# A change to a kernel

A Trainium2 kernel in raw Bass. Each change is traced through the code before it is run; then its result is given, and at the end why.

## The inputs

The reference program's inputs, by name, type and shape:

~~~text
x: float32 [12500, 128]
src: int32 [200000]
dst: int32 [200000]
edge_attr_64: float32 [200000, 64]
edge_weight: float32 [200000]
L0_gnn_weight: float32 [128, 128]
L0_gnn_weight_edge: float32 [64, 128]
L0_gnn_bias: float32 [128]
L1_gnn_W: float32 [128, 128]
L1_gnn_b: float32 [128]
~~~

## The kernel

This version passes the check below. Parts that the changes do not touch are left out, as marked.

~~~python
import concourse.bass as bass
from concourse import mybir
from contextlib import ExitStack
def gnn_two_layers(nc, x, src, dst, edge_attr, edge_w, w0, w0_edge, b0, w1, b1, out, h_tab, g_tab):
    f32 = mybir.dt.float32
    i32 = mybir.dt.int32
    ALU = mybir.AluOpType
    ACT = mybir.ActivationFunctionType
    AX = mybir.AxisListType
    P = 128
    N, D = x.shape
    E = src.shape[0]
    DE = edge_attr.shape[1]
    K = 4
    CH = K * P
    NC = E // CH
    TAIL = E - NC * CH
    TP = TAIL // K
    assert TP * K == TAIL and 0 < TP < P
    NCH = NC + 1
    U = 6
    IT = NC // U
    assert IT * U == NC
    EF = 3
    LEAD = 5
    TW = NCH + LEAD - 1
    DX = DE + 2
    NB = -(-N // P)
    NT = N - (NB - 1) * P
    NP = (NB + 1) * P
    G = 7
    NG = NB // G
    assert NG * G == NB
    G4 = 4
    B = 2 * G
    NBT = NB // B
    NM = IT + 1
    PAD = 64
    assert all((t * 147) >> 10 == t // G for t in range(NB + 1))
    RG = NC // P
    RR = NC - RG * P
    EPS = 1e-5
    ctx = ExitStack()
    with ctx:
        def sb(name, shape, dt=f32):
            return ctx.enter_context(nc.sbuf_tensor(name, shape, dt))
        def sem(name):
            return ctx.enter_context(nc.semaphore(name))
        agg = sb("agg", [P, 2, NP])
        xs = sb("xs", [P, NB, D])
        dst_tab = sb("dst_tab", [P, K, TW])
        src_tab = sb("src_tab", [P, K, TW])
        w_tab = sb("w_tab", [P, K, TW])
        ring = sb("ring", [P, U, K * D])
        ef = sb("ef", [P, EF, K * DE])
        es = sb("es", [P, EF, K, DX])
        SS = sb("SS", [P, 3, K, P])
        S = SS[:, 0:2]
        SX = SS[:, 2]
        xrel = sb("xrel", [P, K])
        idx = sb("idx", [P, U, K], i32)
# ... lines 62 to 65 left out
        wew = sb("wew", [P, D])
# ... lines 67 to 80 left out
        mn, mx, packed = pre[:, 0:5], pre[:, 5:10], pre[:, 10:15]
        span, extra = pre[:, 15:20].bitcast(i32), pre[:, 20:25].bitcast(i32)
        iota_i = pre[:, P:2 * P].bitcast(i32)
# ... lines 84 to 90 left out
        stats0 = ln[:, 0:6 * NB].rearrange("p (b s) -> p b s", s=6)
        v0, r0, q0, u0, scale0, shift0 = (ln[:, (6 + n) * NB:(7 + n) * NB] for n in range(6))
        RL = 5 * CH
        assert 4 * RL <= NP and RL <= U * K * D
        rows_di = agg[:, 1, 0:RL].bitcast(i32).rearrange("p (g e) -> p g e", g=5)
        rows_si = agg[:, 1, RL:2 * RL].bitcast(i32).rearrange("p (g e) -> p g e", g=5)
        rows_d = agg[:, 1, 2 * RL:3 * RL].rearrange("p (g e) -> p g e", g=5)
        rows_s = agg[:, 1, 3 * RL:4 * RL].rearrange("p (g e) -> p g e", g=5)
        rows_w = ring[:, :, :].rearrange("p u e -> p (u e)")[:, 0:RL].rearrange("p (g e) -> p g e", g=5)
        hbuf = agg[:, 0, 0:NB * P].rearrange("p (b d) -> p b d", d=D)
        bank = [ctx.enter_context(nc.psum_tensor(f"bank{i}", [P, 512], f32)) for i in range(8)]
        iota = bank[7][:, 0:P]
        win = [bank[0], bank[1]]
        winx = bank[2]
        tr = [bank[3], bank[4]]
        gt = [bank[5], bank[6]]
        ZB = [0, 0, 0, 1, 1, 2, 2]
        def z(j):
            at = j - ZB.index(ZB[j])
            return bank[3 + ZB[j]][:, at * D:(at + 1) * D]
        def z_last(j):
            return max(m for m in range(G) if ZB[m] == ZB[j]) + 1
        degs = bank[6][:, 0:2 * G].rearrange("p (g j) -> p g j", j=2)
        x_in = [sem(f"x_in{g}") for g in range(NBT)]
        rows_zero = sem("rows_zero")
        x_zero = sem("x_zero")
        rows_in = sem("rows_in")
        consts_in = sem("consts_in")
        ident_ok = sem("ident_ok")
        iota_ok = sem("iota_ok")
        pads_ok = sem("pads_ok")
        iota_ps = sem("iota_ps")
        rows_f = sem("rows_f")
        meta_t = sem("meta_t")
        tab_t = sem("tab_t")
        tab_ok = sem("tab_ok")
        dchain = sem("dchain")
        var_ok = sem("var_ok")
        sqrt_ok = sem("sqrt_ok")
        affine_ok = sem("affine_ok")
        h_ready = sem("h_ready")
        h_out = sem("h_out")
        agg_zero = sem("agg_zero")
        we_t = sem("we_t")
        we_tc = sem("we_tc")
# ... lines 136 to 138 left out
        ef_in = [sem(f"ef_in{i}") for i in range(EF)]
        es_ready = sem("es_ready")
        class Layer:
            def __init__(self, n):
                self.idx_ready = sem(f"idx_ready{n}")
                self.opened = sem(f"opened{n}")
                self.got = [sem(f"got{n}_{u}") for u in range(U)]
                self.s_ready = sem(f"s_ready{n}")
                self.win_ready = sem(f"win_ready{n}")
                self.added = sem(f"added{n}")
                self.xrel_ok = sem(f"xrel_ok{n}")
                self.sx_ready = sem(f"sx_ready{n}")
                self.winx_ready = sem(f"winx_ready{n}")
                self.addedx = sem(f"addedx{n}")
        L0, L1 = Layer(0), Layer(1)
        rows_s_ok = sem("rows_s_ok")
        rows_d_ok = sem("rows_d_ok")
        mn_ok = sem("mn_ok")
        st_ok = sem("st_ok")
# ... lines 158 to 177 left out
        out_ok = sem("out_ok")
        out_done = sem("out_done")
        block = ctx.enter_context(nc.Block())
        def loop(eng, n, body, first=1):
            for i in range(first):
                body(i)
            with eng.Fori(first, n) as i:
                body(i)
        def ge(eng, s, val):
            if not (isinstance(val, int) and val <= 0):
                eng.wait_ge(s, val)
        def node_groups(eng, i, grp, work):
            if isinstance(i, int) and i == 0:
                return
            n = eng.value_load(final[0:1, bass.ds(i, 1)], min_val=0, max_val=NG)
            with eng.If(n > 0):
                with eng.Fori(0, n):
                    work()
                    eng.reg_add(grp, grp, 1)
            with eng.Else():
                pass
        xg = x[0:(NB - 1) * P, :].rearrange("(b p) d -> p b d", p=P)
        og = out[0:(NB - 1) * P, :].rearrange("(b p) d -> p b d", p=P)
        hg = h_tab.rearrange("(b p) d -> p b d", p=P)
        gg = g_tab.rearrange("(b p) d -> p b d", p=P)
        @block.sync
        def _(sp):
            sp.wait_ge(rows_zero, 3)
            for i, (rows, a) in enumerate(((rows_si, src), (rows_di, dst), (rows_w, edge_w))):
                sp.dma_start(rows[:, 0:RG, :], a[0:RG * P * CH].rearrange("(g c e) -> c g e", g=RG, c=P)
                             ).then_inc(rows_in, 16)
                sp.dma_start(rows[0:RR, RG, :], a[RG * P * CH:NC * CH].rearrange("(c e) -> c e", c=RR)
                             ).then_inc(rows_in, 16)
                sp.dma_start(rows[0:1, RG + 1, 0:TAIL], a[NC * CH:E].rearrange("(c e) -> c e", c=1)
                             ).then_inc(rows_in, 16)
                sp.dma_start(rows[0:1, RG + 1, TAIL:CH], a[E - CH + TAIL:E].rearrange("(c e) -> c e", c=1)
                             ).then_inc(rows_in, 16)
            for g in range(NBT):
                lo, hi = g * B, min((g + 1) * B, NB - 1)
                sp.dma_start(xs[:, lo:hi, :], xg[:, lo:hi, :]).then_inc(x_in[g], 16)
            sp.wait_ge(x_zero, 1)
            sp.dma_start(xs[0:NT, NB - 1, :], x[(NB - 1) * P:N, :]).then_inc(x_in[NBT - 1], 16)
            sp.dma_start(w0_sb[:, :], w0).then_inc(consts_in, 16)
            sp.dma_start(w1_sb[:, :], w1).then_inc(consts_in, 16)
            sp.dma_start(we_sb, w0_edge).then_inc(consts_in, 16)
            sp.dma_start(b0_sb[:, :], b0.partition_broadcast(P)).then_inc(consts_in, 16)
            sp.dma_start(b1_sb[:, :], b1.partition_broadcast(P)).then_inc(consts_in, 16)
            for g in range(NBT):
                sp.wait_ge(h_ready, (g + 1) * B)
                sp.dma_start(hg[:, g * B:(g + 1) * B, :], hbuf[:, g * B:(g + 1) * B, :]).then_inc(h_out, 16)
            def ef_load(c, u):
                ge(sp, es_ready, 2 * (c - EF + 1))
                sp.dma_start(ef[:, u % EF, :], edge_attr[bass.ds(c * CH, CH), :]
                             .rearrange("(p k) d -> p (k d)", k=K)).then_inc(ef_in[u % EF], 16)
            loop(sp, IT, lambda i: [ef_load(i * U + u, u) for u in range(U)])
            sp.wait_ge(es_ready, 2 * (NC - EF + 1))
            sp.dma_start(ef[0:TP, 0, :], edge_attr[NC * CH:E, :].rearrange("(p k) d -> p (k d)", k=K)
                         ).then_inc(ef_in[0], 16)
            with sp.Fori(0, NG - 1) as g:
                sp.wait_ge(out_ok, (g + 1) * G)
                sp.dma_start(og[:, bass.ds(g * G, G), :], xs[:, bass.ds(g * G, G), :]).then_inc(out_done, 16)
            sp.wait_ge(out_ok, NB)
            sp.dma_start(og[:, NB - G:NB - 1, :], xs[:, NB - G:NB - 1, :]).then_inc(out_done, 16)
            sp.dma_start(out[(NB - 1) * P:N, :], xs[0:NT, NB - 1, :]).then_inc(out_done, 16)
            sp.wait_ge(out_done, (NG + 1) * 16)
        @block.gpsimd
        def _(pool):
            pool.memset(xs[:, NB - 1, :], 0.0).then_inc(x_zero, 1)
            for rows in (rows_si, rows_di, rows_w):
                pool.memset(rows[:, RG:RG + 2, :], 0).then_inc(rows_zero, 1)
            pool.memset(ident[:, :], 0.0).then_inc(ident_ok, 1)
            pool.wait_ge(ident_ok, 1)
            pool.affine_select(out=ident[:, :], in_=ident[:, :], compare_op=ALU.not_equal, fill=1.0,
                               base=0, pattern=[[-1, P]], channel_multiplier=1).then_inc(ident_ok, 1)
            pool.iota(iota_i, pattern=[[1, P]], base=0, channel_multiplier=0).then_inc(iota_ok, 1)
            pool.memset(es[:, :, :, :], 1.0).then_inc(es_ones, 1)
            for tab in (dst_tab, src_tab, w_tab):
                pool.memset(tab[:, :, NCH:TW], 0.0).then_inc(pads_ok, 1)
            pool.memset(wew[:, :], 0.0).then_inc(pads_ok, 1)
            pool.memset(pick[:, :], 0.0).then_inc(pick_ok, 1)
            pool.wait_ge(pick_ok, 1)
            pool.affine_select(out=pick[:, :], in_=pick[:, :], compare_op=ALU.not_equal, fill=1.0,
                               base=-DE, pattern=[[-1, 2]], channel_multiplier=1).then_inc(pick_ok, 1)
            pool.wait_ge(mn_ok, 1)
            for g in range(5):
                pool.tensor_scalar(rows_d[:, g, :], rows_d[:, g, :], mn[:, g:g + 1], None, ALU.subtract
                                   ).then_inc(rows_d_ok, 1)
            pool.wait_ge(tab_t, 3 * K)
            pool.memset(agg[:, 1, :], 0.0).then_inc(agg_zero, 1)
            def gathers(L, table, c, u, rows, added):
                pool.wait_ge(L.idx_ready, c + 1)
                ge(pool, L.added, added * (c - U + 1))
                pool.sem_inc(L.opened, 1)
                for k in range(K):
                    pool.indirect_dma_start(
                        ring[0:rows, u, k * D:(k + 1) * D], None, table[:, :],
                        bass.IndirectOffsetOnAxis(ap=idx[0:rows, u, k:k + 1], axis=0),
                    ).then_inc(L.got[u], 16)
            for L, table, done, added in ((L0, h_tab, [(h_out, 16 * NBT)], 2),
                                          (L1, g_tab, [(g_out, 16 * NG)], 1)):
                for s, n in done:
                    pool.wait_ge(s, n)
                loop(pool, IT, lambda i: [gathers(L, table, i * U + u, u, P, added) for u in range(U)])
                gathers(L, table, NC, 0, TP, added)
        @block.scalar
        def _(act):
            def norm_rows(g):
                act.wait_ge(affine_ok, g + 1)
                with act.Fori(g * B, (g + 1) * B) as b:
                    act.activation(hbuf[:, bass.ds(b, 1), :], xs[:, bass.ds(b, 1), :], ACT.Relu,
                                   bias=shift0[:, bass.ds(b, 1)], scale=scale0[:, bass.ds(b, 1)]
                                   ).then_inc(h_ready, 1)
            act.wait_ge(pads_ok, 4)
            for n in range(3 * K):
                act.wait_ge(tab_t, n + 1)
                tab = (src_tab, dst_tab, w_tab)[n // K]
                act.activation(tab[:, n % K, 0:NCH], tr[n % 2][:, 0:NCH], ACT.Copy).then_inc(tab_ok, 1)
            for g in range(NBT):
                act.wait_ge(var_ok, g + 1)
                act.activation(q0[:, g * B:(g + 1) * B], v0[:, g * B:(g + 1) * B], ACT.Sqrt).then_inc(sqrt_ok, 1)
                if g > 0:
                    norm_rows(g - 1)
            norm_rows(NBT - 1)
            act.wait_ge(we_t, 1)
            act.activation(weT, gt[0][:, 0:DE], ACT.Copy).then_inc(we_tc, 1)
            act.wait_ge(wew_t, 1)
            act.activation(wew[0:DE, :], gt[1][0:DE, 0:D], ACT.Copy).then_inc(wew_ok, 1)
            def stage_idx(L, c, u):
                s = u % U
                act.activation(idx[:, s, :], src_tab[:, :, bass.ds(c, 1)].rearrange("p k o -> p (k o)"),
                               ACT.Copy).then_inc(L.idx_ready, 1)
            def step(L, i, u):
                c = i * U + u
                if L is L0:
                    ge(act, L0.added, 2 * (c - EF + 1))
                    act.wait_ge(ef_in[u % EF], 16 * (i * (U // EF) + u // EF + 1))
                    act.activation(es[:, u % EF, :, 0:DE], ef[:, u % EF, :].rearrange("p (k d) -> p k d", k=K),
                                   ACT.Copy).then_inc(es_ready, 1)
                    act.activation(es[:, u % EF, :, DE + 1:DX], w_tab[:, :, bass.ds(c, 1)], ACT.Copy
                                   ).then_inc(es_ready, 1)
                before = u + LEAD - U
                if before >= 0:
                    act.wait_ge(L.got[before], 16 * K * (i + 1))
                elif not (isinstance(i, int) and i == 0):
                    act.wait_ge(L.got[before + U], 16 * K * i)
                stage_idx(L, c + LEAD, u + LEAD)
            def tail_cols():
                act.wait_ge(L0.added, 2 * (NC - EF + 1))
                act.wait_ge(ef_in[0], 16 * (IT * (U // EF) + 1))
                act.activation(es[0:TP, 0, :, 0:DE], ef[0:TP, 0, :].rearrange("p (k d) -> p k d", k=K),
                               ACT.Copy).then_inc(es_ready, 1)
                act.activation(es[0:TP, 0, :, DE + 1:DX], w_tab[0:TP, :, NC:NC + 1], ACT.Copy
                               ).then_inc(es_ready, 1)
# ... lines 331 to 348 left out
            def node_group1(added):
                g = act.snap(grp, min_val=0, max_val=NG - 1)
                act.wait_ge(L1.added, added)
                for j in range(G):
                    act.activation(stage[:, j, 0, :], agg[:, 0, bass.ds((g * G + j) * P, P)], ACT.Copy
                                   ).then_inc(staged1, 1)
                act.wait_ge(out_ok, (g + 1) * G)
            act.wait_ge(tab_ok, 3 * K)
            act.wait_ge(es_ones, 1)
            for L, adds, node_group in ((L0, 2, node_group0), (L1, 1, node_group1)):
                act.reg_mov(grp, 0)
                for c in range(LEAD):
                    stage_idx(L, c, c)
                def body(i):
                    for u in range(U):
                        step(L, i, u)
                    node_groups(act, i, grp, lambda: node_group(adds * U * (i + 1)))
                if L is L0:
                    act.wait_ge(final_ok, 1)
                loop(act, IT, body)
                if L is L0:
                    tail_cols()
                node_groups(act, IT, grp, lambda: node_group(adds * NCH))
        @block.vector
        def _(dve):
            links = [0]
            def link(ins):
                links[0] += 1
                ins.then_inc(dchain, 1)
                dve.wait_ge(dchain, links[0])
            def variance(lk, st, vv, mean2, a, b):
                nc.vector.tensor_tensor(mean2, st[:, :, 1], st[:, :, 4], ALU.add)
                nc.vector.tensor_tensor(a, st[:, :, 1], st[:, :, 4], ALU.subtract)
                lk(nc.vector.tensor_tensor(b, st[:, :, 2], st[:, :, 5], ALU.add))
                nc.vector.tensor_scalar(b, b, 1.0 / D, EPS, ALU.mult, ALU.add)
                lk(nc.vector.tensor_tensor(a, a, a, ALU.mult))
                return nc.vector.scalar_tensor_tensor(out=vv, in0=a, scalar=0.25, in1=b,
                                                      op0=ALU.mult, op1=ALU.add)
            def rsqrt(lk, vv, rr, qq):
                lk(nc.vector.reciprocal(rr, qq))
                lk(nc.vector.tensor_tensor(qq, rr, rr, ALU.mult))
                lk(nc.vector.tensor_tensor(qq, qq, vv, ALU.mult))
                lk(nc.vector.tensor_scalar(qq, qq, -0.5, 1.5, ALU.mult, ALU.add))
                lk(nc.vector.tensor_tensor(rr, rr, qq, ALU.mult))
            dve.wait_ge(rows_in, 12 * 16)
            link(nc.vector.tensor_copy(rows_d, rows_di))
            nc.vector.tensor_reduce(mn, rows_d, AX.X, ALU.min)
            link(nc.vector.tensor_reduce(mx, rows_d, AX.X, ALU.max))
            nc.vector.tensor_tensor(span, mx, mn, ALU.subtract).then_inc(mn_ok, 1)
            dve.wait_ge(mn_ok, 1)
            link(nc.vector.tensor_scalar(extra, span, 7, None, ALU.arith_shift_right))
            nc.vector.scalar_tensor_tensor(out=packed, in0=mn, scalar=float(P), in1=extra,
                                           op0=ALU.mult, op1=ALU.add).then_inc(rows_f, 1)
            nc.vector.tensor_copy(rows_s, rows_si).then_inc(rows_s_ok, 1)
            dve.wait_ge(iota_ok, 1)
            nc.vector.tensor_copy(iota, iota_i).then_inc(iota_ps, 1)
            def least_dst():
                dve.wait_ge(meta_t, 1)
                link(nc.vector.tensor_copy(meta[:, :], gt[0][0:1, 0:NCH]))
                meta_sent = nc.vector.tensor_scalar(rowm.bitcast(i32), meta[:, :], 7, None, ALU.arith_shift_right)
                link(meta_sent)
                nc.vector.memset(least[0], float(NB * P))
                link(nc.vector.memset(least[1], float(NB * P)))
                nc.vector.tensor_reduce(least[0][:, 0:IT - 1], rowm.bitcast(i32)[:, U:NC]
                                        .rearrange("o (i u) -> o i u", u=U), AX.X, ALU.min)
                link(nc.vector.tensor_copy(least[0][:, IT - 1:IT], rowm.bitcast(i32)[:, NC:NCH]))
                n, reach = 0, 1
                while reach < NM:
                    link(nc.vector.tensor_tensor(least[1 - n][:, 0:NM], least[n][:, 0:NM],
                                                 least[n][:, reach:reach + NM], ALU.min))
                    n, reach = 1 - n, 2 * reach
                link(nc.vector.tensor_copy(group_i, least[n][:, 0:NM]))
                link(nc.vector.tensor_scalar(group_s, group_i, 7, None, ALU.arith_shift_right))
                link(nc.vector.tensor_scalar(group_i, group_s, 147.0, None, ALU.mult))
                link(nc.vector.tensor_scalar(group_s, group_i, 10, None, ALU.arith_shift_right))
                nc.vector.tensor_copy(final[:, 0:2], group_s[:, 0:2])
                nc.vector.tensor_tensor(final[:, 2:NM], group_s[:, 2:NM], group_s[:, 1:NM - 1], ALU.subtract
                                        ).then_inc(final_ok, 1)
            def batch(a, g):
                return a[:, g * B:(g + 1) * B]
            def affine0(g):
                dve.wait_ge(sqrt_ok, g + 1)
                rr = batch(r0, g)
                rsqrt(link, batch(v0, g), rr, batch(q0, g))
                nc.vector.tensor_copy(batch(scale0, g), rr)
                nc.vector.scalar_tensor_tensor(out=batch(shift0, g), in0=batch(u0, g), scalar=-0.5, in1=rr,
                                               op0=ALU.mult, op1=ALU.mult).then_inc(affine_ok, 1)
            for g in range(NBT):
                dve.wait_ge(x_in[g], 16 if g < NBT - 1 else 32)
                with dve.Fori(g * B, (g + 1) * B) as b:
                    dve.bn_stats(stats0[:, bass.ds(b, 1), :].rearrange("p o s -> p (o s)"),
                                 xs[:, bass.ds(b, 1), :].rearrange("p o d -> p (o d)")).then_inc(st_ok, 1)
                if g > 0:
                    affine0(g - 1)
                dve.wait_ge(st_ok, (g + 1) * B)
                variance(link, stats0[:, g * B:(g + 1) * B, :], batch(v0, g), batch(u0, g), batch(r0, g),
                         batch(shift0, g)).then_inc(var_ok, 1)
            affine0(NBT - 1)
            least_dst()
            dve.wait_ge(h_out, 16 * NBT)
            nc.vector.memset(agg[:, 0, :], 0.0).then_inc(agg_zero, 1)
            extras = dve.alloc_register("extras_seen")
            writes = dve.alloc_register("xrel_writes")
            start = dve.alloc_register("window_start")
            startx = dve.alloc_register("extra_window_start")
            def one_hot(L, dest, rel):
                for k in range(K):
                    d, w = rel(k)
                    if L is L0:
                        last = nc.vector.tensor_scalar(dest[:, k, :], iota, d, None, ALU.is_equal)
                    else:
                        last = nc.vector.tensor_scalar(dest[:, k, :], iota, d, w, ALU.is_equal, ALU.mult)
                return last
            def add_window(L, at, ps, s):
                ops = [(D, 0)] if L is L1 else [(D, 0), (DX, 1)]
                for rows, plane in ops:
                    w = agg[0:rows, plane, bass.ds(at, P)]
                    nc.vector.tensor_tensor(w, w, ps[0:rows, plane * P:(plane + 1) * P], ALU.add).then_inc(s, 1)
            def build(L, c, u):
                ge(dve, L.win_ready, c - 1)
                col = bass.ds(c, 1)
                one_hot(L, S[:, u % 2], lambda k: (dst_tab[:, k, col], w_tab[:, k, col])).then_inc(L.s_ready, 1)
# ... lines 471 to 497 left out
            LINKS = 16
# ... lines 499 to 501 left out
                def glink(ins):
                    steps[0] += 1
                    ins.then_inc(gchain, 1)
                    dve.wait_ge(gchain, g * LINKS + steps[0])
# ... lines 506 to 541 left out
            def relu_add(g, j, ts, done):
                dve.wait_ge(ts, g * G + (j + 1))
                xb = xs[:, bass.ds(g * G + j, 1), :].rearrange("p o d -> p (o d)")
                nc.vector.scalar_tensor_tensor(out=xb, in0=gbuf[:, j, :], scalar=0.0, in1=xb,
                                               op0=ALU.max, op1=ALU.add).then_inc(done, 1)
            def node_group1():
                g = dve.snap(grp, min_val=0, max_val=NG - 1)
                for j in range(G + 1):
                    if j < G:
                        dve.wait_ge(z1_ready, g * G + z_last(j))
                        nc.vector.scalar_tensor_tensor(out=gbuf[:, j, :], in0=z(j),
                                                       scalar=dinv[:, bass.ds(g * G + j, 1)],
                                                       in1=b1_sb[:, :], op0=ALU.mult, op1=ALU.add
                                                       ).then_inc(t1_ok, 1)
                    if j > 0:
                        relu_add(g, j - 1, t1_ok, out_ok)
            grp = dve.alloc_register("dve_group")
            def edge_loop(L, node_group):
                dve.reg_mov(extras, 0)
                dve.reg_mov(writes, 0)
                dve.reg_mov(grp, 0)
                def body(i):
                    vals = [dve.value_load(meta[0:1, bass.ds(i * U + u, 1)], min_val=0, max_val=N * P)
                            for u in range(U)]
                    build(L, i * U, 0)
                    for u in range(U):
                        if u + 1 < U:
                            build(L, i * U + u + 1, u + 1)
                        finish(L, i * U + u, u, vals[u])
                    node_groups(dve, i, grp, node_group)
                loop(dve, IT, body)
                val = dve.value_load(meta[0:1, NC:NC + 1], min_val=0, max_val=N * P)
                build(L, NC, 0)
                finish(L, NC, 0, val)
                node_groups(dve, IT, grp, node_group)
            dve.wait_ge(consts_in, 5 * 16)
            dve.wait_ge(final_ok, 1)
            dve.wait_ge(tab_ok, 3 * K)
            dve.wait_ge(wew_ok, 1)
            dve.wait_ge(iota_ps, 1)
            dve.wait_ge(agg_zero, 2)
            edge_loop(L0, node_group0)
            dve.wait_ge(seeded, 2 * NG)
            edge_loop(L1, node_group1)
        @block.tensor
        def _(pe):
# ... lines 588 to 593 left out
                last = nc.tensor.transpose(gt[0][0:1, place[g]:place[g] + n], packed[0:n, g:g + 1],
                                           ident[0:n, 0:n])
            last.then_inc(meta_t, 1)
            for n in range(3 * K):
                rows, k = (rows_s, rows_d, rows_w)[n // K], n % K
                ge(pe, tab_ok, n - 1)
                if n == 0:
                    pe.wait_ge(rows_s_ok, 1)
                if n == K:
                    pe.wait_ge(rows_d_ok, 5)
                for g, m in groups:
                    last = nc.tensor.transpose(tr[n % 2][:, place[g]:place[g] + m],
                                               rows[0:m, g, :].rearrange("c (p k) -> c k p", k=K)[:, k, :],
                                               ident[0:m, 0:m])
                last.then_inc(tab_t, 1)
            pe.wait_ge(consts_in, 5 * 16)
            pe.wait_ge(final_ok, 1)
# ... lines 611 to 614 left out
            def sums(L, ps, slot, ti, tiles, rows, s):
                for k in range(K):
                    last = mm(ps[:, 0:P], ring[0:rows, slot, k * D:(k + 1) * D], tiles[0:rows, k, :],
                              start=(k == 0), stop=(k == K - 1))
                if L is L0:
                    for k in range(K):
                        last = mm(ps[0:DX, P:2 * P], es[0:rows, ti, k, :], tiles[0:rows, k, :],
                                  start=(k == 0), stop=(k == K - 1))
                last.then_inc(s, 1)
# ... lines 624 to 653 left out
            def node_group1():
                g = pe.snap(grp, min_val=0, max_val=NG - 1)
                for j in range(G):
                    pe.wait_ge(staged1, g * G + (j + 1))
                    mm(z(j), stage[:, j, 0, :], w1_sb[:, :], start=True, stop=True).then_inc(z1_ready, 1)
            def edge_loop(L, node_group):
                pe.reg_mov(extras, 0)
                pe.reg_mov(grp, 0)
                def body(i):
                    vals = [pe.value_load(meta[0:1, bass.ds(i * U + u, 1)], min_val=0, max_val=N * P)
                            for u in range(U)]
                    for u in range(U):
                        chunk(L, i * U + u, u, P, i + 1, vals[u])
                    node_groups(pe, i, grp, node_group)
                loop(pe, IT, body)
                val = pe.value_load(meta[0:1, NC:NC + 1], min_val=0, max_val=N * P)
                chunk(L, NC, 0, TP, IT + 1, val)
                node_groups(pe, IT, grp, node_group)
# ... lines 672 to 675 left out
_INS = ["x", "src", "dst", "edge_attr_64", "edge_weight", "L0_gnn_weight", "L0_gnn_weight_edge", "L0_gnn_bias",
        "L1_gnn_W", "L1_gnn_b"]
def kernel(**inputs):
# ... lines 679 to 684 left out
    for name in _INS:
        a = _np.ascontiguousarray(inputs[name])
        arrays[f"in_{name}"] = a
        args.append(nc.dram_tensor(f"in_{name}", a.shape, _mybir.dt.from_np(a.dtype), kind="ExternalInput").ap())
    n, d = inputs["x"].shape
    args.append(nc.dram_tensor("out_x", (n, d), _mybir.dt.float32, kind="ExternalOutput").ap())
    padded = -(-n // 128) * 128
    for name in ("h_table", "g_table"):
        args.append(nc.dram_tensor(name, (padded, d), _mybir.dt.float32).ap())
# ... lines 694 to 697 left out
~~~

## The check

Each version is built for the chip and then run in the instruction-level simulator with its race detector on. The run must end, and the outputs must be finite and agree with the reference within bounds. A version can fail by a data race, a semaphore race, a deadlock, NaN or inf, wrong values, a read of memory that it has not written, or a refusal by the build. The simulator fills memory that was never written with NaN and refuses most reads of bytes that still belong to an earlier tile. The race detector takes semaphore waits and drains, with what follows from them, as order. Queue order serves between TensorE's matmuls and transposes, except in the row-tile case below; on another engine it does not order a compute instruction's write after an earlier compute instruction's read, whatever the distance. It also counts as data races, when nothing orders them, two engines on one PSUM bank and 32-partition quadrant, reads included; two matmuls from different row tiles of one tiling mode into one bank and quadrant; and two Pool instructions in which different Q7 cores both read or both write the same 16 partitions, the cores being counted from each operand's start partition. A wait on an engine's compute instruction covers its earlier compute instructions. Most reads of SBUF or PSUM bytes last written under another tensor's name are refused, padding included.

## Change 1, to the kernel above

~~~diff
--- before.py
+++ after.py
@@ -22,8 +22,7 @@
     IT = NC // U
     assert IT * U == NC
     EF = 3
-    LEAD = 5
-    TW = NCH + LEAD - 1
+    HU = U // 2
     DX = DE + 2
     NB = -(-N // P)
     NT = N - (NB - 1) * P
@@ -48,9 +47,8 @@
             return ctx.enter_context(nc.semaphore(name))
         agg = sb("agg", [P, 2, NP])
         xs = sb("xs", [P, NB, D])
-        dst_tab = sb("dst_tab", [P, K, TW])
-        src_tab = sb("src_tab", [P, K, TW])
-        w_tab = sb("w_tab", [P, K, TW])
+        dst_tab = sb("dst_tab", [P, K, NCH])
+        w_tab = sb("w_tab", [P, K, NCH])
         ring = sb("ring", [P, U, K * D])
         ef = sb("ef", [P, EF, K * DE])
         es = sb("es", [P, EF, K, DX])
@@ -91,12 +89,11 @@
         stats0 = ln[:, 0:6 * NB].rearrange("p (b s) -> p b s", s=6)
         v0, r0, q0, u0, scale0, shift0 = (ln[:, (6 + n) * NB:(7 + n) * NB] for n in range(6))
         RL = 5 * CH
-        assert 4 * RL <= NP and RL <= U * K * D
-        rows_di = agg[:, 1, 0:RL].bitcast(i32).rearrange("p (g e) -> p g e", g=5)
-        rows_si = agg[:, 1, RL:2 * RL].bitcast(i32).rearrange("p (g e) -> p g e", g=5)
-        rows_d = agg[:, 1, 2 * RL:3 * RL].rearrange("p (g e) -> p g e", g=5)
-        rows_s = agg[:, 1, 3 * RL:4 * RL].rearrange("p (g e) -> p g e", g=5)
-        rows_w = ring[:, :, :].rearrange("p u e -> p (u e)")[:, 0:RL].rearrange("p (g e) -> p g e", g=5)
+        assert 2 * RL <= NP and RL <= U * K * D
+        rows_w = agg[:, 1, 0:RL].rearrange("p (g e) -> p g e", g=5)
+        rows_d = agg[:, 1, RL:2 * RL].rearrange("p (g e) -> p g e", g=5)
+        rows_di = (ring[:, :, :].rearrange("p u e -> p (u e)")[:, 0:RL].bitcast(i32)
+                   .rearrange("p (g e) -> p g e", g=5))
         hbuf = agg[:, 0, 0:NB * P].rearrange("p (b d) -> p b d", d=D)
         bank = [ctx.enter_context(nc.psum_tensor(f"bank{i}", [P, 512], f32)) for i in range(8)]
         iota = bank[7][:, 0:P]
@@ -118,7 +115,7 @@
         consts_in = sem("consts_in")
         ident_ok = sem("ident_ok")
         iota_ok = sem("iota_ok")
-        pads_ok = sem("pads_ok")
+        wew_zero = sem("wew_zero")
         iota_ps = sem("iota_ps")
         rows_f = sem("rows_f")
         meta_t = sem("meta_t")
@@ -129,7 +126,7 @@
         sqrt_ok = sem("sqrt_ok")
         affine_ok = sem("affine_ok")
         h_ready = sem("h_ready")
-        h_out = sem("h_out")
+        h_out = [sem(f"h_out{g}") for g in range(NBT)]
         agg_zero = sem("agg_zero")
         we_t = sem("we_t")
         we_tc = sem("we_tc")
@@ -140,7 +137,7 @@
         es_ready = sem("es_ready")
         class Layer:
             def __init__(self, n):
-                self.idx_ready = sem(f"idx_ready{n}")
+                self.idx_in = [sem(f"idx_in{n}_{h}") for h in range(2)]
                 self.opened = sem(f"opened{n}")
                 self.got = [sem(f"got{n}_{u}") for u in range(U)]
                 self.s_ready = sem(f"s_ready{n}")
@@ -151,7 +148,7 @@
                 self.winx_ready = sem(f"winx_ready{n}")
                 self.addedx = sem(f"addedx{n}")
         L0, L1 = Layer(0), Layer(1)
-        rows_s_ok = sem("rows_s_ok")
+        rows_float = sem("rows_float")
         rows_d_ok = sem("rows_d_ok")
         mn_ok = sem("mn_ok")
         st_ok = sem("st_ok")
@@ -202,21 +199,24 @@
         gg = g_tab.rearrange("(b p) d -> p b d", p=P)
         @block.sync
         def _(sp):
-            sp.wait_ge(rows_zero, 3)
-            for i, (rows, a) in enumerate(((rows_si, src), (rows_di, dst), (rows_w, edge_w))):
-                sp.dma_start(rows[:, 0:RG, :], a[0:RG * P * CH].rearrange("(g c e) -> c g e", g=RG, c=P)
-                             ).then_inc(rows_in, 16)
-                sp.dma_start(rows[0:RR, RG, :], a[RG * P * CH:NC * CH].rearrange("(c e) -> c e", c=RR)
-                             ).then_inc(rows_in, 16)
-                sp.dma_start(rows[0:1, RG + 1, 0:TAIL], a[NC * CH:E].rearrange("(c e) -> c e", c=1)
-                             ).then_inc(rows_in, 16)
-                sp.dma_start(rows[0:1, RG + 1, TAIL:CH], a[E - CH + TAIL:E].rearrange("(c e) -> c e", c=1)
-                             ).then_inc(rows_in, 16)
+            def load_idx(L, i, h, used):
+                for u in range(h * HU, (h + 1) * HU):
+                    for s, n in used(u):
+                        ge(sp, s, n)
+                sp.dma_start(idx[:, h * HU:(h + 1) * HU, :],
+                             src[bass.ds((i * U + h * HU) * CH, HU * CH)]
+                             .rearrange("(u p k) -> p u k", u=HU, k=K)).then_inc(L.idx_in[h], 16)
+            def load_idx_tail(L):
+                sp.wait_ge(L.got[0], 16 * K * IT)
+                sp.dma_start(idx[0:TP, 0, :], src[NC * CH:E].rearrange("(p k) -> p k", k=K)
+                             ).then_inc(L.idx_in[0], 16)
             for g in range(NBT):
                 lo, hi = g * B, min((g + 1) * B, NB - 1)
                 sp.dma_start(xs[:, lo:hi, :], xg[:, lo:hi, :]).then_inc(x_in[g], 16)
             sp.wait_ge(x_zero, 1)
             sp.dma_start(xs[0:NT, NB - 1, :], x[(NB - 1) * P:N, :]).then_inc(x_in[NBT - 1], 16)
+            for h in range(2):
+                load_idx(L0, 0, h, lambda u: [])
             sp.dma_start(w0_sb[:, :], w0).then_inc(consts_in, 16)
             sp.dma_start(w1_sb[:, :], w1).then_inc(consts_in, 16)
             sp.dma_start(we_sb, w0_edge).then_inc(consts_in, 16)
@@ -224,26 +224,34 @@
             sp.dma_start(b1_sb[:, :], b1.partition_broadcast(P)).then_inc(consts_in, 16)
             for g in range(NBT):
                 sp.wait_ge(h_ready, (g + 1) * B)
-                sp.dma_start(hg[:, g * B:(g + 1) * B, :], hbuf[:, g * B:(g + 1) * B, :]).then_inc(h_out, 16)
+                sp.dma_start(hg[:, g * B:(g + 1) * B, :], hbuf[:, g * B:(g + 1) * B, :]).then_inc(h_out[g], 16)
             def ef_load(c, u):
                 ge(sp, es_ready, 2 * (c - EF + 1))
                 sp.dma_start(ef[:, u % EF, :], edge_attr[bass.ds(c * CH, CH), :]
                              .rearrange("(p k) d -> p (k d)", k=K)).then_inc(ef_in[u % EF], 16)
-            loop(sp, IT, lambda i: [ef_load(i * U + u, u) for u in range(U)])
+            def body0(i):
+                for h in range(2):
+                    if not isinstance(i, int):
+                        load_idx(L0, i, h, lambda u: [(L0.got[u], 16 * K * i)])
+                    for u in range(h * HU, (h + 1) * HU):
+                        ef_load(i * U + u, u)
+            loop(sp, IT, body0)
+            load_idx_tail(L0)
             sp.wait_ge(es_ready, 2 * (NC - EF + 1))
             sp.dma_start(ef[0:TP, 0, :], edge_attr[NC * CH:E, :].rearrange("(p k) d -> p (k d)", k=K)
                          ).then_inc(ef_in[0], 16)
-            with sp.Fori(0, NG - 1) as g:
-                sp.wait_ge(out_ok, (g + 1) * G)
-                sp.dma_start(og[:, bass.ds(g * G, G), :], xs[:, bass.ds(g * G, G), :]).then_inc(out_done, 16)
-            sp.wait_ge(out_ok, NB)
-            sp.dma_start(og[:, NB - G:NB - 1, :], xs[:, NB - G:NB - 1, :]).then_inc(out_done, 16)
-            sp.dma_start(out[(NB - 1) * P:N, :], xs[0:NT, NB - 1, :]).then_inc(out_done, 16)
-            sp.wait_ge(out_done, (NG + 1) * 16)
+            def body1(i):
+                for h in range(2):
+                    if isinstance(i, int):
+                        load_idx(L1, i, h, lambda u: [(L0.got[u], 16 * K * (IT + (u == 0)))])
+                    else:
+                        load_idx(L1, i, h, lambda u: [(L1.got[u], 16 * K * i)])
+            loop(sp, IT, body1)
+            load_idx_tail(L1)
         @block.gpsimd
         def _(pool):
             pool.memset(xs[:, NB - 1, :], 0.0).then_inc(x_zero, 1)
-            for rows in (rows_si, rows_di, rows_w):
+            for rows in (rows_di, rows_w):
                 pool.memset(rows[:, RG:RG + 2, :], 0).then_inc(rows_zero, 1)
             pool.memset(ident[:, :], 0.0).then_inc(ident_ok, 1)
             pool.wait_ge(ident_ok, 1)
@@ -251,21 +259,23 @@
                                base=0, pattern=[[-1, P]], channel_multiplier=1).then_inc(ident_ok, 1)
             pool.iota(iota_i, pattern=[[1, P]], base=0, channel_multiplier=0).then_inc(iota_ok, 1)
             pool.memset(es[:, :, :, :], 1.0).then_inc(es_ones, 1)
-            for tab in (dst_tab, src_tab, w_tab):
-                pool.memset(tab[:, :, NCH:TW], 0.0).then_inc(pads_ok, 1)
-            pool.memset(wew[:, :], 0.0).then_inc(pads_ok, 1)
+            pool.memset(wew[:, :], 0.0).then_inc(wew_zero, 1)
             pool.memset(pick[:, :], 0.0).then_inc(pick_ok, 1)
             pool.wait_ge(pick_ok, 1)
             pool.affine_select(out=pick[:, :], in_=pick[:, :], compare_op=ALU.not_equal, fill=1.0,
                                base=-DE, pattern=[[-1, 2]], channel_multiplier=1).then_inc(pick_ok, 1)
+            pool.memset(agg[:, 1, 2 * RL:NP], 0.0).then_inc(agg_zero, 1)
+            pool.wait_ge(rows_in, 8 * 16)
+            pool.tensor_copy(rows_d, rows_di).then_inc(rows_float, 1)
             pool.wait_ge(mn_ok, 1)
             for g in range(5):
                 pool.tensor_scalar(rows_d[:, g, :], rows_d[:, g, :], mn[:, g:g + 1], None, ALU.subtract
                                    ).then_inc(rows_d_ok, 1)
-            pool.wait_ge(tab_t, 3 * K)
-            pool.memset(agg[:, 1, :], 0.0).then_inc(agg_zero, 1)
-            def gathers(L, table, c, u, rows, added):
-                pool.wait_ge(L.idx_ready, c + 1)
+            pool.wait_ge(rows_float, 1)
+            def gathers(L, table, i, u, rows, added):
+                c = i * U + u
+                if u % HU == 0:
+                    pool.wait_ge(L.idx_in[u // HU], 16 * (i + 1))
                 ge(pool, L.added, added * (c - U + 1))
                 pool.sem_inc(L.opened, 1)
                 for k in range(K):
@@ -273,54 +283,55 @@
                         ring[0:rows, u, k * D:(k + 1) * D], None, table[:, :],
                         bass.IndirectOffsetOnAxis(ap=idx[0:rows, u, k:k + 1], axis=0),
                     ).then_inc(L.got[u], 16)
-            for L, table, done, added in ((L0, h_tab, [(h_out, 16 * NBT)], 2),
+            for L, table, done, added in ((L0, h_tab, [(s, 16) for s in h_out], 2),
                                           (L1, g_tab, [(g_out, 16 * NG)], 1)):
                 for s, n in done:
                     pool.wait_ge(s, n)
-                loop(pool, IT, lambda i: [gathers(L, table, i * U + u, u, P, added) for u in range(U)])
-                gathers(L, table, NC, 0, TP, added)
+                loop(pool, IT, lambda i: [gathers(L, table, i, u, P, added) for u in range(U)])
+                gathers(L, table, IT, 0, TP, added)
         @block.scalar
         def _(act):
             def norm_rows(g):
                 act.wait_ge(affine_ok, g + 1)
-                with act.Fori(g * B, (g + 1) * B) as b:
+                for b in range(g * B, (g + 1) * B):
                     act.activation(hbuf[:, bass.ds(b, 1), :], xs[:, bass.ds(b, 1), :], ACT.Relu,
                                    bias=shift0[:, bass.ds(b, 1)], scale=scale0[:, bass.ds(b, 1)]
                                    ).then_inc(h_ready, 1)
-            act.wait_ge(pads_ok, 4)
-            for n in range(3 * K):
-                act.wait_ge(tab_t, n + 1)
-                tab = (src_tab, dst_tab, w_tab)[n // K]
-                act.activation(tab[:, n % K, 0:NCH], tr[n % 2][:, 0:NCH], ACT.Copy).then_inc(tab_ok, 1)
+            def tables(lo, hi):
+                for n in range(lo, hi):
+                    act.wait_ge(tab_t, n + 1)
+                    act.activation((dst_tab, w_tab)[n // K][:, n % K, :], tr[n % 2][:, 0:NCH], ACT.Copy
+                                   ).then_inc(tab_ok, 1)
+            act.wait_ge(rows_zero, 2)
+            for i, (rows, a) in enumerate(((rows_di, dst), (rows_w, edge_w))):
+                act.dma_start(rows[:, 0:RG, :], a[0:RG * P * CH].rearrange("(g c e) -> c g e", g=RG, c=P)
+                              ).then_inc(rows_in, 16)
+                act.dma_start(rows[0:RR, RG, :], a[RG * P * CH:NC * CH].rearrange("(c e) -> c e", c=RR)
+                              ).then_inc(rows_in, 16)
+                act.dma_start(rows[0:1, RG + 1, 0:TAIL], a[NC * CH:E].rearrange("(c e) -> c e", c=1)
+                              ).then_inc(rows_in, 16)
+                act.dma_start(rows[0:1, RG + 1, TAIL:CH], a[E - CH + TAIL:E].rearrange("(c e) -> c e", c=1)
+                              ).then_inc(rows_in, 16)
             for g in range(NBT):
                 act.wait_ge(var_ok, g + 1)
                 act.activation(q0[:, g * B:(g + 1) * B], v0[:, g * B:(g + 1) * B], ACT.Sqrt).then_inc(sqrt_ok, 1)
                 if g > 0:
                     norm_rows(g - 1)
             norm_rows(NBT - 1)
+            tables(0, 2 * K)
             act.wait_ge(we_t, 1)
             act.activation(weT, gt[0][:, 0:DE], ACT.Copy).then_inc(we_tc, 1)
             act.wait_ge(wew_t, 1)
+            act.wait_ge(wew_zero, 1)
             act.activation(wew[0:DE, :], gt[1][0:DE, 0:D], ACT.Copy).then_inc(wew_ok, 1)
-            def stage_idx(L, c, u):
-                s = u % U
-                act.activation(idx[:, s, :], src_tab[:, :, bass.ds(c, 1)].rearrange("p k o -> p (k o)"),
-                               ACT.Copy).then_inc(L.idx_ready, 1)
-            def step(L, i, u):
+            def edge_cols(i, u):
                 c = i * U + u
-                if L is L0:
-                    ge(act, L0.added, 2 * (c - EF + 1))
-                    act.wait_ge(ef_in[u % EF], 16 * (i * (U // EF) + u // EF + 1))
-                    act.activation(es[:, u % EF, :, 0:DE], ef[:, u % EF, :].rearrange("p (k d) -> p k d", k=K),
-                                   ACT.Copy).then_inc(es_ready, 1)
-                    act.activation(es[:, u % EF, :, DE + 1:DX], w_tab[:, :, bass.ds(c, 1)], ACT.Copy
-                                   ).then_inc(es_ready, 1)
-                before = u + LEAD - U
-                if before >= 0:
-                    act.wait_ge(L.got[before], 16 * K * (i + 1))
-                elif not (isinstance(i, int) and i == 0):
-                    act.wait_ge(L.got[before + U], 16 * K * i)
-                stage_idx(L, c + LEAD, u + LEAD)
+                ge(act, L0.added, 2 * (c - EF + 1))
+                act.wait_ge(ef_in[u % EF], 16 * (i * (U // EF) + u // EF + 1))
+                act.activation(es[:, u % EF, :, 0:DE], ef[:, u % EF, :].rearrange("p (k d) -> p k d", k=K),
+                               ACT.Copy).then_inc(es_ready, 1)
+                act.activation(es[:, u % EF, :, DE + 1:DX], w_tab[:, :, bass.ds(c, 1)], ACT.Copy
+                               ).then_inc(es_ready, 1)
             def tail_cols():
                 act.wait_ge(L0.added, 2 * (NC - EF + 1))
                 act.wait_ge(ef_in[0], 16 * (IT * (U // EF) + 1))
@@ -352,16 +363,22 @@
                 for j in range(G):
                     act.activation(stage[:, j, 0, :], agg[:, 0, bass.ds((g * G + j) * P, P)], ACT.Copy
                                    ).then_inc(staged1, 1)
-                act.wait_ge(out_ok, (g + 1) * G)
-            act.wait_ge(tab_ok, 3 * K)
+                with act.If(g < NG - 1):
+                    g = act.snap(grp, min_val=0, max_val=NG - 2)
+                    act.wait_ge(out_ok, (g + 1) * G)
+                    act.dma_start(og[:, bass.ds(g * G, G), :], xs[:, bass.ds(g * G, G), :]).then_inc(out_done, 16)
+                with act.Else():
+                    act.wait_ge(out_ok, NB)
+                    act.dma_start(og[:, NB - G:NB - 1, :], xs[:, NB - G:NB - 1, :]).then_inc(out_done, 16)
+                    act.dma_start(out[(NB - 1) * P:N, :], xs[0:NT, NB - 1, :]).then_inc(out_done, 16)
+            act.wait_ge(tab_ok, 2 * K)
             act.wait_ge(es_ones, 1)
             for L, adds, node_group in ((L0, 2, node_group0), (L1, 1, node_group1)):
                 act.reg_mov(grp, 0)
-                for c in range(LEAD):
-                    stage_idx(L, c, c)
                 def body(i):
-                    for u in range(U):
-                        step(L, i, u)
+                    if L is L0:
+                        for u in range(U):
+                            edge_cols(i, u)
                     node_groups(act, i, grp, lambda: node_group(adds * U * (i + 1)))
                 if L is L0:
                     act.wait_ge(final_ok, 1)
@@ -369,6 +386,7 @@
                 if L is L0:
                     tail_cols()
                 node_groups(act, IT, grp, lambda: node_group(adds * NCH))
+            act.wait_ge(out_done, (NG + 1) * 16)
         @block.vector
         def _(dve):
             links = [0]
@@ -390,18 +408,17 @@
                 lk(nc.vector.tensor_tensor(qq, qq, vv, ALU.mult))
                 lk(nc.vector.tensor_scalar(qq, qq, -0.5, 1.5, ALU.mult, ALU.add))
                 lk(nc.vector.tensor_tensor(rr, rr, qq, ALU.mult))
-            dve.wait_ge(rows_in, 12 * 16)
-            link(nc.vector.tensor_copy(rows_d, rows_di))
-            nc.vector.tensor_reduce(mn, rows_d, AX.X, ALU.min)
-            link(nc.vector.tensor_reduce(mx, rows_d, AX.X, ALU.max))
-            nc.vector.tensor_tensor(span, mx, mn, ALU.subtract).then_inc(mn_ok, 1)
-            dve.wait_ge(mn_ok, 1)
-            link(nc.vector.tensor_scalar(extra, span, 7, None, ALU.arith_shift_right))
-            nc.vector.scalar_tensor_tensor(out=packed, in0=mn, scalar=float(P), in1=extra,
-                                           op0=ALU.mult, op1=ALU.add).then_inc(rows_f, 1)
-            nc.vector.tensor_copy(rows_s, rows_si).then_inc(rows_s_ok, 1)
-            dve.wait_ge(iota_ok, 1)
-            nc.vector.tensor_copy(iota, iota_i).then_inc(iota_ps, 1)
+            def windows():
+                dve.wait_ge(rows_float, 1)
+                nc.vector.tensor_reduce(mn, rows_d, AX.X, ALU.min)
+                link(nc.vector.tensor_reduce(mx, rows_d, AX.X, ALU.max))
+                nc.vector.tensor_tensor(span, mx, mn, ALU.subtract).then_inc(mn_ok, 1)
+                dve.wait_ge(mn_ok, 1)
+                link(nc.vector.tensor_scalar(extra, span, 7, None, ALU.arith_shift_right))
+                nc.vector.scalar_tensor_tensor(out=packed, in0=mn, scalar=float(P), in1=extra,
+                                               op0=ALU.mult, op1=ALU.add).then_inc(rows_f, 1)
+                dve.wait_ge(iota_ok, 1)
+                nc.vector.tensor_copy(iota, iota_i).then_inc(iota_ps, 1)
             def least_dst():
                 dve.wait_ge(meta_t, 1)
                 link(nc.vector.tensor_copy(meta[:, :], gt[0][0:1, 0:NCH]))
@@ -435,7 +452,7 @@
                                                op0=ALU.mult, op1=ALU.mult).then_inc(affine_ok, 1)
             for g in range(NBT):
                 dve.wait_ge(x_in[g], 16 if g < NBT - 1 else 32)
-                with dve.Fori(g * B, (g + 1) * B) as b:
+                for b in range(g * B, (g + 1) * B):
                     dve.bn_stats(stats0[:, bass.ds(b, 1), :].rearrange("p o s -> p (o s)"),
                                  xs[:, bass.ds(b, 1), :].rearrange("p o d -> p (o d)")).then_inc(st_ok, 1)
                 if g > 0:
@@ -443,10 +460,16 @@
                 dve.wait_ge(st_ok, (g + 1) * B)
                 variance(link, stats0[:, g * B:(g + 1) * B, :], batch(v0, g), batch(u0, g), batch(r0, g),
                          batch(shift0, g)).then_inc(var_ok, 1)
+                if g == 1:
+                    windows()
             affine0(NBT - 1)
+            dve.wait_ge(tab_t, 2 * K)
+            nc.vector.memset(agg[:, 1, 0:2 * RL], 0.0).then_inc(agg_zero, 1)
             least_dst()
-            dve.wait_ge(h_out, 16 * NBT)
-            nc.vector.memset(agg[:, 0, :], 0.0).then_inc(agg_zero, 1)
+            nc.vector.memset(agg[:, 0, NB * P:NP], 0.0).then_inc(agg_zero, 1)
+            for g in range(NBT):
+                dve.wait_ge(h_out[g], 16)
+                nc.vector.memset(agg[:, 0, g * B * P:(g + 1) * B * P], 0.0).then_inc(agg_zero, 1)
             extras = dve.alloc_register("extras_seen")
             writes = dve.alloc_register("xrel_writes")
             start = dve.alloc_register("window_start")
@@ -576,10 +599,10 @@
                 node_groups(dve, IT, grp, node_group)
             dve.wait_ge(consts_in, 5 * 16)
             dve.wait_ge(final_ok, 1)
-            dve.wait_ge(tab_ok, 3 * K)
+            dve.wait_ge(tab_ok, 2 * K)
             dve.wait_ge(wew_ok, 1)
             dve.wait_ge(iota_ps, 1)
-            dve.wait_ge(agg_zero, 2)
+            dve.wait_ge(agg_zero, NBT + 3)
             edge_loop(L0, node_group0)
             dve.wait_ge(seeded, 2 * NG)
             edge_loop(L1, node_group1)
@@ -594,12 +617,10 @@
                 last = nc.tensor.transpose(gt[0][0:1, place[g]:place[g] + n], packed[0:n, g:g + 1],
                                            ident[0:n, 0:n])
             last.then_inc(meta_t, 1)
-            for n in range(3 * K):
-                rows, k = (rows_s, rows_d, rows_w)[n // K], n % K
+            for n in range(2 * K):
+                rows, k = (rows_d, rows_w)[n // K], n % K
                 ge(pe, tab_ok, n - 1)
                 if n == 0:
-                    pe.wait_ge(rows_s_ok, 1)
-                if n == K:
                     pe.wait_ge(rows_d_ok, 5)
                 for g, m in groups:
                     last = nc.tensor.transpose(tr[n % 2][:, place[g]:place[g] + m],
~~~

### Trace

1. The hunks in order.
- LEAD and TW go, HU=3 comes. src_tab is dropped; dst_tab and w_tab shrink to NCH columns.
- rows_w moves to agg plane 1 [0:RL], rows_d to [RL:2RL], rows_di to ring. rows_si and rows_s go.
- Semaphores: pads_ok becomes wew_zero, h_out becomes a list, idx_ready becomes idx_in[2], rows_s_ok becomes rows_float.
- SP loads idx straight from src by halves and no longer loads rows or stores outputs.
- Pool: two row memsets, memset of agg[:,1,2RL:NP], tensor_copy to rows_d, gathers wait on idx_in.
- ACT: issues the row DMAs, tables after norm_rows, stage_idx gone, output DMAs in node_group1.
- DVE: windows() after the variance of g=1, split agg memsets, wait NBT+3.
- PE: 2K table transposes instead of 3K.

2. Index layout. The old path put edge c·512+p·4+k into src_tab[p,k,c]. The new source `src[bass.ds((i * U + h * HU) * CH, HU * CH)]` with "(u p k) -> p u k" gives idx[p, 3h+u, k] = edge (6i+3h+u)·512+4p+k. They agree. The tail takes src[NC·CH:E] as "(p k) -> p k" into idx[0:TP,0,:], as the tail gather reads. The copy is integer to integer.

3. Can an idx load overwrite indices still in use in L0? For i=1, h=0, SP waits got[0..2] ≥ 64, exactly the four gathers of trip 0 on each slot. For i=2 the value is 128; for the tail, got[0] ≥ 64·IT. A gather of trip i cannot be issued before idx_in reaches 16(i+1), so no later increments can fill an earlier count. Every got wait meets the full sum.

4. L1, i=0: h=0 waits L0.got[0] ≥ 64(IT+1), including the tail gather, and got[1], got[2] ≥ 64·IT; h=1 waits got[3..5] ≥ 64·IT. Later trips use L1.got at 64i. The L1 tail waits L1.got[0] ≥ 64·IT. The tail gather calls gathers with i=IT, u=0: c=NC, wait idx_in[0] ≥ 16(IT+1). Increments on idx_in[0] are IT+1, on idx_in[1] IT. Counts match.

5. Does SP's order form a cycle with ef_load? ef_load(c) needs es of chunk c-3, which needs chunk c-6 added. Before idx for trip i, h=0, SP has passed c=6i-1, needing chunk 6i-7, a chunk of trip i-2. The h=0 load needs gathers of slots 0..2 in trip i-1, whose ring wait is for chunks up to 6i-10. Before h=1 of trip i, ef_load(6i+2) needs chunk 6i-4 added, in trip i-1, whose indices are already loaded. No cycle. The tail idx load precedes the tail ef load and needs only gathers of trip IT-1.

6. Row staging. Pool memsets groups RG and RG+1 of rows_di and rows_w, rows_zero=2; ACT waits 2, then issues 8 DMAs, rows_in=128. Pool waits 128, so tensor_copy reads a complete rows_di: groups 0..RG-1 by full DMA, the rest memset or loaded. rows_float=1 frees DVE's reduces. Pool subtracts only after mn_ok, incremented after both reduces finished through link. Pool cores keep their own partitions, all operands starting at partition 0. The operands are SBUF, which Pool may access.

7. Ring reuse: the gathers write ring only after `pool.wait_ge(rows_float, 1)`, so the read of rows_di is complete. It is the same tensor name, so no stale tensor name arises.

8. PE reads rows_w with no direct wait on rows_in. It waits rows_d_ok ≥ 5, which follows Pool's wait on all 8 DMAs. That closes it. tr banks 3 and 4 alternate; transpose n waits tab_ok ≥ n-1, so ACT has read the bank two steps earlier. The last value is 8, which ACT and DVE wait for.

9. Zeroing of agg. Plane 1: Pool zeroes 2RL:NP, which holds no rows view now; DVE zeroes 0:2RL after tab_t ≥ 8, when all transposes of rows_d and rows_w are done, Pool's writes lying before them. Plane 0: NB·P:NP lies outside hbuf; each batch is zeroed after h_out[g] ≥ 16, the store having followed h_ready (g+1)·B. Increments: 1 Pool + 1 + 1 + NBT = NBT+3, the value waited. No increment can be missing.

10. Start-up order. ACT now does Sqrt and norm_rows before tables. PE stalls at tab_ok until then, but meta_t precedes the tables. DVE reaches tab_t only after affine0(NBT-1), which releases norm_rows and then tables. least_dst follows and gives final_ok, on which PE goes to we_t; ACT waits we_t after tables. h_out depends on SP, whose earlier loads need only x_zero. windows() at g=1 needs rows_float from Pool and ACT's DMAs, already issued. No cycle shows.

11. windows() against ln: mn, mx, extra and packed live in pre, whose backing line is left out. In the old order packed stayed live for PE while bn_stats wrote ln with no wait on meta_t, so pre and ln must be disjoint there. A backing of pre inside the ring tail cannot be excluded from the printed lines; nothing printed shows one.

12. wew: the Pool memset increments wew_zero, and ACT waits it before writing wew[0:DE]. Shrunk tables: printed reads reach column NC = NCH-1 at most. chunk, finish and node_group0 are partly left out.

13. Output. g < NG-1: wait out_ok ≥ (g+1)·G, store blocks g·7..g·7+6; the largest g is NG-2, ending at NB-7, inside og's NB-1 blocks. Else: out_ok ≥ NB and two stores. out_done totals (NG-1)+2 = NG+1 DMAs, awaited at the end as (NG+1)·16. Both branches wait before stage is rewritten, so the removed wait keeps its role. ACT is an HWDGE issuer per the Trainium skill's page "DMA: Bandwidth & Descriptors".

14. ACT's removed waits on got: es writes are still guarded by L0.added, ef reads by ef_in; in L1 ACT's activations touch only stage and agg, behind L1.added.

15. Forecast: no fault follows from the printed lines. The riskiest new access is SP's overwrite of half of idx while gathers may use it, closed by `[(L0.got[u], 16 * K * i)]` for every slot of the half and by IT + (u == 0) at the layer boundary. The residual risk is in unseen aliases of pre. A pass is expected.

Verdict before the run: it passes the check (chance of passing: 83 in 100).

### Result

The version passed the check.

## Why change 1 passed

A near version failed with a data race:

~~~text
RaceCondition: Single-core race (core 0)
WRITE(ring) without proper synchronization with prior op READ(ring) which is PE instruction #26, but this WRITE is only synchronized with PE instructions through #0. The current op is SDMA packets on SWDGE queue 0 (qPoolDynamic) engines 0,1,2,3,4,5,6,7,8,9,10,11,12,13,14,15 (#0 on engine 0).
Prior Instruction I-4860 :  PE Matmult wait:S[tab_ok]>=3 out=[dt.float32@bank3_set:[[512, 128], [1, 128]]] in=[dt.float32@ident_set:[[128, 128], [1, 128]], dt.float32@ring_set:[[3072, 128], [4, 128]]] start_tensor_calc=True stop_tensor_calc=True is_transpose=True tile_size=(128, 128) tile_position=(0, 0) 
[cut]
~~~

From that version to this one:

~~~diff
--- before.py
+++ after.py
@@ -91,7 +91,8 @@
         RL = 5 * CH
         assert 2 * RL <= NP and RL <= U * K * D
-        rows_di = agg[:, 1, 0:RL].bitcast(i32).rearrange("p (g e) -> p g e", g=5)
+        rows_w = agg[:, 1, 0:RL].rearrange("p (g e) -> p g e", g=5)
         rows_d = agg[:, 1, RL:2 * RL].rearrange("p (g e) -> p g e", g=5)
-        rows_w = ring[:, :, :].rearrange("p u e -> p (u e)")[:, 0:RL].rearrange("p (g e) -> p g e", g=5)
+        rows_di = (ring[:, :, :].rearrange("p u e -> p (u e)")[:, 0:RL].bitcast(i32)
+                   .rearrange("p (g e) -> p g e", g=5))
         hbuf = agg[:, 0, 0:NB * P].rearrange("p (b d) -> p b d", d=D)
         bank = [ctx.enter_context(nc.psum_tensor(f"bank{i}", [P, 512], f32)) for i in range(8)]
@@ -271,4 +272,5 @@
                 pool.tensor_scalar(rows_d[:, g, :], rows_d[:, g, :], mn[:, g:g + 1], None, ALU.subtract
                                    ).then_inc(rows_d_ok, 1)
+            pool.wait_ge(rows_float, 1)
             def gathers(L, table, i, u, rows, added):
                 c = i * U + u
@@ -362,9 +364,10 @@
                     act.activation(stage[:, j, 0, :], agg[:, 0, bass.ds((g * G + j) * P, P)], ACT.Copy
                                    ).then_inc(staged1, 1)
-                act.wait_ge(out_ok, (g + 1) * G)
                 with act.If(g < NG - 1):
                     g = act.snap(grp, min_val=0, max_val=NG - 2)
+                    act.wait_ge(out_ok, (g + 1) * G)
                     act.dma_start(og[:, bass.ds(g * G, G), :], xs[:, bass.ds(g * G, G), :]).then_inc(out_done, 16)
                 with act.Else():
+                    act.wait_ge(out_ok, NB)
                     act.dma_start(og[:, NB - G:NB - 1, :], xs[:, NB - G:NB - 1, :]).then_inc(out_done, 16)
                     act.dma_start(out[(NB - 1) * P:N, :], xs[0:NT, NB - 1, :]).then_inc(out_done, 16)
~~~

The weak place is `ring`, which stages rows before the gathers fill it. The change removes Pool's `pool.wait_ge(tab_t, 3 * K)`, which had kept the gathers behind every PE table transpose. ACT now runs `norm_rows` before `tables(0, 2 * K)`, so `h_out` can release the gathers while PE is still transposing.

The near version kept `rows_w` in `ring`. Its message names a qPoolDynamic write of `ring` against a PE transpose waiting `tab_ok` >= 3. By `ge(pe, tab_ok, n - 1)` that is n = 4, the first transpose of `rows_w`, into bank3. The Pool queue was ordered with PE only through #0.

Here `rows_w` lives in `agg[:, 1, 0:RL]`. `ring` holds only `rows_di`, whose sole reader is Pool's `tensor_copy`; `pool.wait_ge(rows_float, 1)` precedes the gathers. That wait is explicit, though `mn_ok` already follows DVE's wait on `rows_float`, so the relocation is the decisive part. The vacated `agg` range is zeroed only after `dve.wait_ge(tab_t, 2 * K)`.

The deciding rule comes from the check and the message: a write needs a wait covering another engine's earlier read.

On a chip. No chip run of this version is shown, and a pass in the simulator leaves that open.

The trace in hindsight. The forecast was right. Step 7 quotes `pool.wait_ge(rows_float, 1)` before the gathers' writes of `ring`. Step 9 closes the other half with tab_t >= 8 before `rows_w` is zeroed. 

Recounted: `idx_in[0]` receives IT + 1 increments per layer, `agg_zero` receives NBT + 3, and `out_done` covers NG + 1 DMAs. The forecast ranked the `idx` overwrite first, whereas the near run broke at `ring`.

Step 11 rested on the left-out backing of `pre`, and step 12 on left-out parts of `chunk`, `finish` and `node_group0`. The pass settles both doubts for the simulator only.

To carry over. When a scratch view shares a buffer with later gathers and a broad wait is removed, list every engine that still reads the view and find the wait that puts each read before the first gather.
